# Graph network: edge messages, node update and three graph convolutions

A Trainium2 kernel in raw Bass, and a series of changes to it. Each change is traced through the code, then its result is given.

`setup` prepares weights, tables and branch flags, `message_pass` and `update_nodes` handle edges and nodes, and `convolve` runs once for each of three layers. In `convolve` the GPSIMD queue gathers the source rows of a super tile of 1024 edges into a ring of four slots, the vector engine builds the one-hot `pick`, the tensor engine multiplies into one of two PSUM slots `ps`, and the vector engine adds the 192-column window into `acc`. The flag `wide` selects a fallback that visits every 128-column window instead. Chunks of 512 columns are ended inside the loop where `ends_at` is set after a pair of super tiles, and the remaining ones after the loop where `late` is set. The semaphores `picked`, `summed`, `added`, `dst_free` and `rows_used` order the engines and the reuse of slots.

## The inputs

The reference program's inputs, by name, type and shape:

~~~text
x: float32 [12500, 128]
src: int32 [200000]
dst: int32 [200000]
edge_attr_64: float32 [200000, 64]
edge_weight1: float32 [200000, 1]
L0_gnn_u: float32 [8, 32]
L0_gnn_W1a: float32 [192, 128]
L0_gnn_b1a: float32 [128]
L0_gnn_W1b: float32 [128, 128]
L0_gnn_b1b: float32 [128]
L0_gnn_W2a: float32 [256, 128]
L0_gnn_b2a: float32 [128]
L0_gnn_W2b: float32 [128, 128]
L0_gnn_b2b: float32 [128]
L1_gnn_lin0_w: float32 [128, 128]
L1_gnn_lin0_b: float32 [128]
L1_gnn_lin1_w: float32 [128, 128]
L1_gnn_lin1_b: float32 [128]
L1_gnn_conv_w: float32 [3, 128, 128]
L1_gnn_conv_b: float32 [3, 128]
L1_gnn_bn_gamma: float32 [3, 128]
L1_gnn_bn_beta: float32 [3, 128]
L1_gnn_bn_mean: float32 [3, 128]
L1_gnn_bn_var: float32 [3, 128]
~~~

## The kernel

This version passes the check below. Parts that the changes do not touch are left out, as marked.

~~~python
from contextlib import ExitStack
import numpy as np
import concourse.bass as bass
from concourse import mybir
ALU = mybir.AluOpType
ACT = mybir.ActivationFunctionType
AXX = mybir.AxisListType.X
F32 = mybir.dt.float32
I32 = mybir.dt.int32
I16 = mybir.dt.int16
P = 128
FEATURES = 128
EDGE_FEATURES = 64
TILES = 8
EDGES = TILES * P
HALF = TILES // 2
CHUNK = 512
QUARTERS = CHUNK // P
LEAD = P - EDGE_FEATURES
WINDOW = LEAD + P
STEP = P
TABLES = 4
EPS = 1e-5
LAYERS = 3
GROUPS = [range(q, min(q + 3, TILES)) for q in range(0, TILES, 3)]
ZEROS = 1536
EARLY = 4
FEW = 3
RING = 4
def sizes(nodes, edges):
    chunks = -(-(nodes + 1 + WINDOW) // CHUNK)
    supers = -(-edges // EDGES)
    return (chunks + chunks % 2) * CHUNK, supers + -supers % RING
def build(nc, nodes, edges, ins, out):
    NP, SUPERS = sizes(nodes, edges)
    NCHUNK = NP // CHUNK
    ROWW = FEATURES + 1
    TROWS = NP + P
    p_table = nc.dram_tensor("p_table", [NP, FEATURES], F32, kind="Internal").ap()
    g_tables = [nc.dram_tensor(f"g_table{k}", [NP, FEATURES], F32, kind="Internal").ap() for k in range(2)]
    assert NP < 1 << 15
    index16 = nc.dram_tensor("index16", [SUPERS, 2, EDGES], I16, kind="Internal").ap()
    x1_rows = nc.dram_tensor("x1_rows", [NP, FEATURES], F32, kind="Internal").ap()
    dinv_row = nc.dram_tensor("dinv_row", [1, NP], F32, kind="Internal").ap()
    sums = [nc.dram_tensor(f"sums{k}", [TROWS, ROWW], F32, kind="Internal").ap() for k in range(TABLES)]
    whole = ExitStack()
    with whole:
        def sb(name, shape, dt=F32):
            return whole.enter_context(nc.sbuf_tensor(name, shape, dt))
        sem = lambda name: whole.enter_context(nc.semaphore(name))
# ... lines 51 to 94 left out
def setup(nc, t, ins, p_table, index16, sums, NP, NCHUNK, TROWS):
# ... lines 96 to 101 left out
    REST = 16 * (len(squares) + len(rows) + 3)
    SUPERS = index16.shape[0]
# ... lines 104 to 106 left out
    with ExitStack() as ctx:
        def sb(name, shape, dt=F32):
            return ctx.enter_context(nc.sbuf_tensor(name, shape, dt))
# ... lines 110 to 114 left out
        PAIRS = SUPERS // 2
# ... lines 116 to 120 left out
        ps = [ctx.enter_context(nc.psum_tensor(f"ps{b}", [P, QUARTERS, FEATURES], F32)) for b in range(2)]
        sem = lambda name: ctx.enter_context(nc.semaphore(name))
# ... lines 123 to 131 left out
        ps_w = ctx.enter_context(nc.psum_tensor("ps_w", [P, 2, FEATURES], F32))
        block = ctx.enter_context(nc.Block())
        @block.sync
        def _(sp):
            sp.dma_start(w1x[:, :], ins["W1a"][0:FEATURES, :]).then_inc(weights_in, 16)
            sp.dma_start(b1a_r[:, :], ins["b1a"].rearrange("(a n) -> a n", a=1).to_broadcast([P, FEATURES])).then_inc(weights_in, 16)
            for b in range(2):
                sp.sem_inc(stored[b], 16)
            with sp.Fori(0, NCHUNK // 2) as i:
                for b in range(2):
                    c = i * 2 + b
                    sp.wait_ge(multiplied, c + 1)
                    sp.dma_start(xc[:, b, :], ins["xT"][:, bass.ds(c * CHUNK, CHUNK)]).then_inc(x_in[b], 16)
        @block.gpsimd
        def _(pool):
            nc.gpsimd.memset(ident[:, :], 0.0).then_inc(made, 1)
            nc.gpsimd.memset(triangle[:, :], 1.0).then_inc(made, 1)
            nc.gpsimd.memset(ones[:, :], 1.0)
            nc.gpsimd.memset(t["eps"][:, :], EPS)
            pool.wait_ge(made, 2)
            nc.gpsimd.affine_select(out=ident[:, :], in_=ident[:, :], compare_op=ALU.not_equal, fill=1.0, base=0,
                                    pattern=[[-1, P]], channel_multiplier=1).then_inc(made, 1)
            nc.gpsimd.affine_select(out=triangle[:, :], in_=triangle[:, :], compare_op=ALU.is_ge, fill=0.0, base=0,
                                    pattern=[[-1, P]], channel_multiplier=1).then_inc(made, 1)
            nc.gpsimd.iota(t["iota_w"][:, :], pattern=[[1, WINDOW]], base=0, channel_multiplier=0,
                           allow_small_or_imprecise_dtypes=True).then_inc(made, 1)
            for j, offset in enumerate((-EDGE_FEATURES, LEAD, 0)):
                nc.gpsimd.iota(t["part_node"][:, j:j + 1], pattern=[[0, 1]], base=offset, channel_multiplier=1,
                               allow_small_or_imprecise_dtypes=True).then_inc(made, 1)
            nc.gpsimd.iota(t["starts"][:, :], pattern=[[STEP, NP // STEP]], base=0, channel_multiplier=0,
                           allow_small_or_imprecise_dtypes=True).then_inc(made, 1)
            nc.gpsimd.iota(t["spare"][:, :], pattern=[[0, 1]], base=NP, channel_multiplier=1,
                           allow_small_or_imprecise_dtypes=True).then_inc(made, 1)
            nc.gpsimd.iota(chunk_no[:, :], pattern=[[1, NCHUNK]], base=0, channel_multiplier=0,
                           allow_small_or_imprecise_dtypes=True).then_inc(made, 1)
            nc.gpsimd.iota(chunk_end[:, :], pattern=[[CHUNK, NCHUNK]], base=CHUNK, channel_multiplier=0,
                           allow_small_or_imprecise_dtypes=True).then_inc(made, 1)
            pool.wait_ge(cleared, 1)
            for j, (table, at, width) in enumerate(pieces):
                if j > EARLY:
                    pool.wait_ge(multiplied, 2 + (j - EARLY) * NCHUNK // (len(pieces) - EARLY))
                pool.dma_start(table.rearrange("(p a) c -> p (a c)", p=P)[:, at:at + width], dinv[:, 0:width]).then_inc(zeroed, 16)
            pool.wait_ge(steps, 6)
            nc.gpsimd.partition_all_reduce(most[:, :], beyond[:, :], P, bass.bass_isa.ReduceOp.max).then_inc(reduced, 1)
            pool.wait_ge(zeroed, 16 * len(pieces))
        @block.tensor
        def _(pe):
            pe.sem_inc(multiplied, 2)
            pe.wait_ge(weights_in, 32)
            with pe.Fori(0, NCHUNK // 2) as i:
                for b in range(2):
                    c = i * 2 + b
                    pe.wait_ge(x_in[b], (i + 1) * 16)
                    pe.wait_ge(biased, c + 1)
                    for q in range(QUARTERS):
                        last = nc.tensor.matmul(ps[b][:, q, :], xc[:, b, q * P:(q + 1) * P], w1x[:, :], start=True, stop=True)
                    last.then_inc(multiplied, 1)
            pe.wait_ge(bn, 1)
            nc.tensor.transpose(ps_w[:, 0, :], t["w1b"][:, :], ident[:, :])
            nc.tensor.transpose(ps_w[:, 1, :], t["b1b_r"][:, :], ident[:, :]).then_inc(turned, 1)
            pe.wait_ge(copied, 1)
            for j in range(2):
                last = nc.tensor.matmul(ps_w[:, j, :], turned_w[:, j, :], t["w2g"][:, :], start=True, stop=True)
            last.then_inc(joined, 1)
        @block.vector
        def _(dve):
            nc.vector.memset(dinv[:, 0:ZEROS], 0.0).then_inc(cleared, 1)
            dve.sem_inc(biased, 2)
            dve.wait_ge(dst_in, 32)
            nc.vector.tensor_tensor(place[:, :, :], dst_c[:, :, :], t["first"][:, :].unsqueeze(2).to_broadcast([P, SUPERS, TILES]),
                                    ALU.subtract).then_inc(steps, 1)
# ... lines 203 to 206 left out
            dve.wait_ge(steps, 3)
            nc.vector.tensor_scalar(ends[:, 2:3], ends[:, 0:1], -1.0, None, ALU.mult).then_inc(steps, 1)
            nc.vector.tensor_scalar(ends[:, 3:4], ends[:, 1:2], float(WINDOW - 1), None, ALU.subtract).then_inc(steps, 1)
            dve.wait_ge(steps, 5)
            nc.vector.tensor_tensor(beyond[:, :], ends[:, 2:3], ends[:, 3:4], ALU.max).then_inc(steps, 1)
            dve.wait_ge(made, 12)
            pair_first = t["first"][:, :].rearrange("p (n two) -> p n two", two=2)[:, 1:, 0]
            nc.vector.tensor_tensor(passed[:, :, :], pair_first.unsqueeze(2).to_broadcast([P, PAIRS - 1, NCHUNK]),
                                    chunk_end[:, :].unsqueeze(1).to_broadcast([P, PAIRS - 1, NCHUNK]), ALU.is_ge).then_inc(steps, 1)
            nc.vector.memset(full[:, 0:1], 0.0)
            nc.vector.tensor_tensor(drop[:, :], t["first"][:, 0:SUPERS - 1], t["first"][:, 1:], ALU.subtract).then_inc(steps, 1)
            dve.wait_ge(steps, 8)
            nc.vector.tensor_reduce(full[:, 1:PAIRS], passed[:, :, :], AXX, ALU.add).then_inc(steps, 1)
            nc.vector.tensor_reduce(worst[:, 0:1], drop[:, :], AXX, ALU.max).then_inc(steps, 1)
            dve.wait_ge(steps, 10)
            nc.vector.tensor_scalar(full[:, PAIRS:], full[:, PAIRS - 1:PAIRS], 0.0, None, ALU.add).then_inc(steps, 1)
            dve.wait_ge(steps, 11)
            nc.vector.tensor_tensor(more[:, :], full[:, 1:], full[:, 0:PAIRS], ALU.subtract).then_inc(steps, 1)
            nc.vector.tensor_scalar(t["chunk_at"][:, :], full[:, 0:PAIRS], 0.0, None, ALU.add)
            dve.wait_ge(steps, 12)
            nc.vector.tensor_reduce(worst[:, 1:2], more[:, :], AXX, ALU.max).then_inc(steps, 1)
            for j, (_, count) in enumerate(rounds):
                dve.wait_ge(index_in, 32 * j + 32)
                if j > 0:
                    dve.wait_ge(index_stored, 16 * j)
                nc.vector.tensor_scalar(short_index[0:count, :, :], whole_index[0:count, :, :], 0.0, None, ALU.add).then_inc(shortened, 1)
            nc.vector.memset(dinv[:, ZEROS:], 0.0)
            conv_b, gamma, beta, mean, var = (t["cols"][:, 2 + LAYERS * j:2 + LAYERS * (j + 1)] for j in range(5))
            dve.wait_ge(bn, 1)
            nc.vector.reciprocal(t["bn_d"][:, :], t["bn_t"][:, :]).then_inc(bn, 1)
            dve.wait_ge(bn, 2)
            nc.vector.tensor_tensor(t["bn_s"][:, :], t["bn_d"][:, :], gamma, ALU.mult).then_inc(bn, 1)
            nc.vector.tensor_tensor(t["bn_t"][:, :], conv_b, mean, ALU.subtract).then_inc(bn, 1)
            dve.wait_ge(bn, 4)
            nc.vector.tensor_tensor(t["bn_d"][:, :], t["bn_t"][:, :], t["bn_s"][:, :], ALU.mult).then_inc(bn, 1)
            dve.wait_ge(bn, 5)
            nc.vector.tensor_tensor(t["bn_b"][:, :], t["bn_d"][:, :], beta, ALU.add)
            dve.wait_ge(weights_in, 32)
            with dve.Fori(0, NCHUNK // 2) as i:
                for b in range(2):
                    c = i * 2 + b
                    dve.wait_ge(multiplied, c + 3)
                    dve.wait_ge(stored[b], (i + 1) * 16)
                    nc.vector.tensor_tensor(pr[:, b, :, :], ps[b][:, :, :],
                                            b1a_r[:, :].unsqueeze(1).to_broadcast([P, QUARTERS, FEATURES]),
                                            ALU.add).then_inc(biased, 1)
            dve.wait_ge(reduced, 1)
            nc.vector.tensor_scalar(t["wide"][:, :], most[:, :], 0.0, None, ALU.is_gt)
            dve.wait_ge(steps, 13)
            nc.vector.tensor_scalar(good[:, 0:1], most[:, :], 0.0, None, ALU.is_le).then_inc(steps, 1)
            nc.vector.tensor_scalar(good[:, 1:2], worst[:, 1:2], 1.0, None, ALU.is_le).then_inc(steps, 1)
            dve.wait_ge(steps, 15)
            nc.vector.scalar_tensor_tensor(out=early[:, :], in0=worst[:, 0:1], scalar=0.0, in1=good[:, 0:1],
                                           op0=ALU.is_le, op1=ALU.mult).then_inc(steps, 1)
            dve.wait_ge(steps, 16)
            nc.vector.tensor_tensor(early[:, :], early[:, :], good[:, 1:2], ALU.mult).then_inc(steps, 1)
            dve.wait_ge(steps, 17)
            nc.vector.tensor_scalar(t["ends_at"][:, :], more[:, :], early[:, 0:1], None, ALU.mult)
            nc.vector.tensor_tensor(worst[:, 0:1], full[:, PAIRS:], early[:, :], ALU.mult).then_inc(steps, 1)
            dve.wait_ge(steps, 18)
            nc.vector.tensor_scalar(t["late"][:, :], chunk_no[:, :], worst[:, 0:1], None, ALU.is_ge)
        @block.scalar
        def _(act):
            act.dma_start(dst_c[:, :, :].rearrange("p n t -> p (n t)"), ins["dst_cols"]).then_inc(dst_in, 16)
            act.dma_start(t["first"][:, :], ins["first"].to_broadcast([P, SUPERS])).then_inc(dst_in, 16)
            act.dma_start(t["cols"][:, :], ins["cols"]).then_inc(rest_in, 16)
            for j, (n, count) in enumerate(rounds):
                if j > 0:
                    act.wait_ge(shortened, j)
                for part, name in enumerate(("src_flat", "dst_flat")):
                    act.dma_start(whole_index[0:count, part, :], ins[name].rearrange("a (n e) -> (a n) e", e=EDGES)[n:n + count, :]).then_inc(index_in, 16)
                act.wait_ge(shortened, j + 1)
                act.dma_start(index16[n:n + count, :, :], short_index[0:count, :, :]).then_inc(index_stored, 16)
            for tile, source in squares:
                act.dma_start(tile[:, :], source).then_inc(rest_in, 16)
            for tile, name in rows:
                act.dma_start(tile[:, :], ins[name].rearrange("(a n) -> a n", a=1).to_broadcast([P, FEATURES])).then_inc(rest_in, 16)
            act.dma_start(t["conv"][:, :, :], ins["conv_w"].rearrange("l k n -> k l n")).then_inc(rest_in, 16)
            act.dma_start(t["first_i"][:, :], ins["first"]).then_inc(rest_in, 16)
            act.wait_ge(rest_in, REST)
            act.wait_ge(made, 12)
            nc.scalar.activation(t["bn_t"][:, :], t["cols"][:, 2 + 4 * LAYERS:2 + 5 * LAYERS], ACT.Sqrt,
                                 bias=t["eps"][:, 0:1]).then_inc(bn, 1)
            with act.Fori(0, NCHUNK // 2) as i:
                for b in range(2):
                    c = i * 2 + b
                    act.wait_ge(biased, c + 3)
                    act.dma_start(p_table[bass.ds(c * CHUNK, CHUNK), :].rearrange("(q p) n -> p q n", p=P),
                                  pr[:, b, :, :]).then_inc(stored[b], 16)
            act.wait_ge(turned, 1)
            nc.scalar.activation(turned_w[:, :, :], ps_w[:, :, :], ACT.Copy).then_inc(copied, 1)
            act.wait_ge(joined, 1)
            nc.scalar.activation(t["w1g"][:, :], ps_w[:, 0, :], ACT.Copy)
            nc.scalar.activation(t["b1g_r"][:, :], ps_w[:, 1, :], ACT.Copy)
            for b in range(2):
                act.wait_ge(stored[b], 16 * (NCHUNK // 2 + 1))
            act.wait_ge(index_stored, 16 * len(rounds))
def each_way(eng, t, program):
    flag = eng.value_load(t["wide"][0:1, 0:1], min_val=0, max_val=1)
    with eng.If(flag):
        program(True)
    with eng.Else():
        program(False)
def visits(eng, wide, n, slot, windows, carrier):
    if not wide:
        yield n, slot, None
        return
    eng.sem_inc(carrier, 1)
    with eng.Fori(0, windows // 2) as v:
        for s in range(2):
            yield n * windows + v * 2 + s, s, v * 2 + s
def message_pass(nc, t, ins, p_table, index16, sums, SUPERS):
    dinv, ident, ones = t["dinv"], t["ident"], t["ones"]
    NP = dinv.shape[1]
    WINDOWS = NP // STEP
    carrier = t["carrier"]
    with ExitStack() as ctx:
        def sb(name, shape, dt=F32):
            return ctx.enter_context(nc.sbuf_tensor(name, shape, dt))
# ... lines 326 to 344 left out
        ps_rows = [ctx.enter_context(nc.psum_tensor(f"ps_rows{h}", [P, HALF, FEATURES], F32)) for h in range(2)]
        ps_total = [ctx.enter_context(nc.psum_tensor(f"ps_total{g}", [P, len(group), FEATURES + 1], F32)) for g, group in enumerate(GROUPS)]
        ps_degree = ctx.enter_context(nc.psum_tensor("ps_degree", [P, WINDOW], F32))
        sem = lambda name: ctx.enter_context(nc.semaphore(name))
# ... lines 349 to 359 left out
        CREDIT = 4
        block = ctx.enter_context(nc.Block())
        @block.sync
        def _(sp):
            def program(wide):
                with sp.Fori(0, SUPERS // 2) as i:
                    for b in range(2):
                        n = i * 2 + b
                        sp.wait_ge(index_free, n + 1)
                        sp.dma_start(index_b[:, b, :, :], index16[bass.ds(n, 1), :, :].to_broadcast([P, 2, EDGES])).then_inc(index_in[b], 16)
                        sp.dma_start(src_c[:, b, :], ins["src_cols"][:, bass.ds(n * TILES, TILES)]).then_inc(index_in[b], 16)
                        sp.wait_ge(attr_free, n + 1)
                        sp.dma_start(mixed[0:EDGE_FEATURES, b, :], ins["attrT"][:, bass.ds(n * EDGES, EDGES)]).then_inc(attr_in[b], 16)
                        for m, s, w in visits(sp, wide, n, b, WINDOWS, carrier):
                            base = w * STEP if wide else sp.value_load(t["first_i"][0:1, bass.ds(n, 1)], min_val=0, max_val=NP - WINDOW)
                            sp.wait_ge(visited, m * 2 + 2)
                            if not wide:
                                sp.dma_start(mixed_w[lead, s, :], p_table[bass.ds(base, LEAD), :]).then_inc(window_in[s], 16)
                            sp.dma_start(window[:, s, :], p_table[bass.ds(base if wide else base + LEAD, P), :]).then_inc(window_in[s], 16)
            for b in range(2):
                sp.dma_start(mixed_w[0:EDGE_FEATURES, b, :], ins["W1a"][FEATURES:, :]).then_inc(weights_in, 16)
            each_way(sp, t, program)
        @block.vector
        def _(dve):
            def pick_out(wide, n, m, s, b, w):
                if wide:
                    nc.vector.tensor_scalar(nodes_w[:, s, 1:2], t["part_node"][:, 2:3], t["starts"][:, bass.ds(w, 1)], None, ALU.add).then_inc(nodes_ready, 1)
                else:
                    nc.vector.tensor_scalar(nodes_w[:, s, :], t["part_node"][:, 0:2], t["first"][:, bass.ds(n, 1)], None, ALU.add).then_inc(nodes_ready, 1)
                dve.wait_ge(nodes_ready, m + 1)
                dve.wait_ge(visited, m * 2 + 2)
                if not wide:
                    nc.vector.tensor_scalar(mixed[lead, s, :], index_b[lead, b, 1, :], nodes_w[lead, s, 0:1], 0.0, ALU.is_equal, ALU.add,
                                            accum_out=degree_c[lead, s, 0:1]).then_inc(picks_ready, 1)
                nc.vector.tensor_scalar(pick[:, s, :], index_b[:, b, 1, :], nodes_w[:, s, 1:2], 0.0, ALU.is_equal, ALU.add,
                                        accum_out=degree_c[:, s, 1:2]).then_inc(picks_ready, 1)
            def spread_degrees(wide, m, s):
                dve.wait_ge(picks_ready, m + 1 if wide else m * 2 + 2)
                if not wide:
                    nc.vector.tensor_scalar(degree_lead[lead, s, :], ident[lead, lead], degree_c[lead, s, 0:1], None, ALU.mult).then_inc(degree_ready, 1)
                nc.vector.tensor_scalar(degree_main[:, s, :], ident[:, :], degree_c[:, s, 1:2], None, ALU.mult).then_inc(degree_ready, 1)
            def compare_sources(n, b):
                nc.vector.tensor_scalar(source[:, :], src_c[:, b, :], 0.0, None, ALU.add).then_inc(steps, 1)
                nc.vector.tensor_scalar(offset[:, :], src_c[:, b, :], -1.0, t["spare"][:, 0:1], ALU.mult, ALU.add).then_inc(steps, 1)
                dve.wait_ge(steps, n * 3 + 2)
                for q in range(TILES):
# ... lines 406 to 408 left out
            def find_targets(n, b):
                dve.wait_ge(same_ready, n + 1)
                nc.vector.scalar_tensor_tensor(out=moved[:, :], in0=rank[:, :], scalar=1.0, in1=offset[:, :],
                                               op0=ALU.is_gt, op1=ALU.mult).then_inc(steps, 1)
                dve.wait_ge(steps, n * 3 + 3)
                dve.wait_ge(total_free, n + 1)
# ... lines 415 to 420 left out
            def program(wide):
                with dve.Fori(0, SUPERS // 2) as i:
                    for b in range(2):
                        n = i * 2 + b
                        dve.wait_ge(index_in[b], (i + 1) * 32)
                        if not wide:
                            pick_out(wide, n, n, b, b, None)
                            spread_degrees(wide, n, b)
                        else:
                            dve.wait_ge(attr_free, n + 1)
                        compare_sources(n, b)
                        find_targets(n, b)
                        for m, s, w in visits(dve, wide, n, b, WINDOWS, carrier):
                            if wide:
                                pick_out(wide, n, m, s, b, w)
                                spread_degrees(wide, m, s)
                                add_degrees(wide, m, w * STEP)
                        dve.wait_ge(target_ready, n + 1)
                        dve.sem_inc(index_free, 1)
                        if not wide:
                            add_degrees(wide, n, dve.value_load(t["first_i"][0:1, bass.ds(n, 1)], min_val=0, max_val=NP - WINDOW))
# ... lines 442 to 504 left out
        def _(act):
            def program(wide):
                with act.Fori(0, SUPERS // 2) as i:
                    for b in range(2):
                        n = i * 2 + b
                        for h in range(2):
                            last = (n + 1) * WINDOWS - 1 if wide else n
                            act.wait_ge(visited, last * 2 + CREDIT + h + 1)
                            nc.scalar.activation(rows[:, b, h * HALF:(h + 1) * HALF, 0:FEATURES], ps_rows[h][:, :, :], ACT.Relu).then_inc(rows_ready, 1)
                        act.wait_ge(total_free, n + 1)
                        for g, group in enumerate(GROUPS):
                            act.wait_ge(total_done, n * len(GROUPS) + g + 1)
                            nc.scalar.activation(total[:, b, group[0]:group[-1] + 1, :], ps_total[g][:, :, :], ACT.Copy).then_inc(total_ready, 1)
            act.sem_inc(rows_ready, 2)
            act.sem_inc(total_ready, len(GROUPS))
            each_way(act, t, program)
        @block.gpsimd
        def _(pool):
            nc.gpsimd.memset(rows[:, :, :, FEATURES:], 1.0).then_inc(ones_ready, 1)
            pool.sem_inc(total_free, 1)
            for k in range(TABLES):
                pool.dma_start(sums[k][NP + P - 1:, 0:1], ones[0:1, 0:1]).then_inc(added[k], 16)
            with pool.Fori(0, SUPERS // 2) as i:
                for b in range(2):
                    n = i * 2 + b
                    pool.wait_ge(target_ready, n + 1)
                    for q in range(TILES):
                        k = q % TABLES
                        for g, group in enumerate(GROUPS):
                            if q == group[0]:
                                pool.wait_ge(total_ready, (n + 1) * len(GROUPS) + g + 1)
                        pool.wait_ge(added[k], (n * (TILES // TABLES) + q // TABLES) * 16 + 16)
                        pool.sem_inc(total_free if q == TABLES - 1 else issued, 1)
                        pool.indirect_dma_start(sums[k], bass.IndirectOffsetOnAxis(ap=target[:, b, q:q + 1], axis=0),
                                                total[:, b, q, :], None, compute_op=ALU.add).then_inc(added[k], 16)
            for k in range(TABLES):
                pool.wait_ge(added[k], SUPERS * (16 * TILES // TABLES) + 16)
def degree_roots(nc, degree, row):
    with ExitStack() as ctx:
        spread = ctx.enter_context(nc.sbuf_tensor("spread", [P, degree.shape[1] // P], F32))
        moved, rooted = ctx.enter_context(nc.semaphore("degrees_moved")), ctx.enter_context(nc.semaphore("rooted"))
# ... lines 546 to 548 left out
        def _(sp):
            sp.dma_start(row, degree[0:1, :]).then_inc(moved, 16)
            sp.wait_ge(moved, 16)
            sp.dma_start(spread[:, :], over_partitions).then_inc(moved, 16)
            sp.wait_ge(rooted, 2)
            sp.dma_start(over_partitions, spread[:, :]).then_inc(moved, 16)
            sp.wait_ge(moved, 48)
        @block.scalar
        def _(act):
            act.wait_ge(moved, 32)
            nc.scalar.activation(spread[:, :], spread[:, :], ACT.Sqrt, bias=1.0).then_inc(rooted, 1)
        @block.vector
        def _(dve):
            dve.wait_ge(rooted, 1)
            nc.vector.reciprocal(spread[:, :], spread[:, :]).then_inc(rooted, 1)
# ... lines 564 to 579 left out
def update_nodes(nc, t, ins, sums, dinv_row, x1_rows, g_table, NCHUNK):
# ... lines 581 to 584 left out
    with ExitStack() as ctx:
        def sb(name, shape, dt=F32):
            return ctx.enter_context(nc.sbuf_tensor(name, shape, dt))
# ... lines 588 to 598 left out
        pa, pb, po, pt, pl, pc, pd = (ctx.enter_context(nc.psum_tensor(x, spread, F32)) for x in ("pa", "pb", "po", "pt", "pl", "pc", "pd"))
        flat = lambda ps: ps[:, :, :].rearrange("p q n -> p (q n)")
        sem = lambda name: ctx.enter_context(nc.semaphore(name))
# ... lines 602 to 610 left out
        def _(sp):
            def step(k, live):
                if live(0):
                    c, b, _ = live(0)
                    at = bass.ds(c * CHUNK, CHUNK)
                    sp.wait_ge(summed, c + 1)
                    sp.wait_ge(pair23, c + 1)
                    for j in range(TABLES):
                        sp.dma_start(part[:, b, j, :, :], sums[j][at, :].rearrange("(q p) n -> p q n", p=P)).then_inc(part_in[b], 16)
                    sp.wait_ge(mid_ready, c + 1)
                    sp.wait_ge(biased, c + 1)
                    sp.sem_inc(carrier, 1)
                    sp.dma_start(dinv[:, at], dinv_row[:, at].to_broadcast([P, CHUNK])).then_inc(x_in[b], 16)
                    sp.dma_start(x_cols[:, b, :], ins["xT"][:, at]).then_inc(x_in[b], 16)
                    sp.dma_start(x_rows[:, b, :, :], ins["x"][at, :].rearrange("(q p) n -> p q n", p=P)).then_inc(x_in[b], 16)
            pipeline(sp, NCHUNK, 4, step)
        @block.gpsimd
        def _(pool):
            def step(k, live):
                if live(0):
                    c, b, used = live(0)
                    pool.wait_ge(part_in[b], used * 16 * TABLES + 16 * TABLES)
                    pool.wait_ge(summed, c + 2)
                    nc.gpsimd.tensor_tensor(total01[:, :, :], part[:, b, 0, :, :], part[:, b, 1, :, :], ALU.add).then_inc(pair01, 1)
                    nc.gpsimd.tensor_tensor(total23[:, :, :], part[:, b, 2, :, :], part[:, b, 3, :, :], ALU.add).then_inc(pair23, 1)
                    pool.wait_ge(x_in[b], used * 48 + 48)
                    pool.wait_ge(res_ready, c + 1)
                    nc.gpsimd.tensor_tensor(x_bias[:, b, :, :], x_rows[:, b, :, :], t["b2b_r"][:, :].unsqueeze(1).to_broadcast(spread),
                                            ALU.add).then_inc(biased, 1)
            pool.sem_inc(pair23, 2)
            pool.sem_inc(biased, 2)
            pipeline(pool, NCHUNK, 4, step)
        @block.vector
        def _(dve):
            def step(k, live):
# ... lines 646 to 668 left out
                if live(0):
                    c, b, _ = live(0)
                    dve.wait_ge(summed, c + 3)
                    nc.vector.tensor_scalar(count[:, 0, :], total[:, b, :, FEATURES], 1.0, None, ALU.max).then_inc(clipped, 1)
                    nc.vector.tensor_scalar(count[:, 2, :], total[:, b, :, FEATURES], 1.0, None, ALU.min).then_inc(clipped, 1)
                    dve.wait_ge(clipped, c * 2 + 2)
                    nc.vector.reciprocal(count[:, 1, :], count[:, 0, :]).then_inc(inverted, 1)
                    dve.wait_ge(inverted, c + 1)
                    for tile, j in ((scale_d, 1), (some_d, 2)):
                        nc.vector.tensor_tensor(tile[:, b, :, :], ident[:, :].unsqueeze(1).to_broadcast(spread),
                                                count[:, j, :].unsqueeze(2).to_broadcast(spread), ALU.mult).then_inc(diagonals, 1)
                if live(1):
                    c, b, _ = live(1)
# ... lines 682 to 733 left out
        def _(act):
            def step(k, live):
# ... lines 736 to 759 left out
                if live(3):
                    c, b, used = live(3)
                    act.wait_ge(projected, c + 1)
                    nc.scalar.activation(acc[:, bass.ds(c * CHUNK, CHUNK)], flat(pd), ACT.Copy).then_inc(acc_ready, 1)
                    act.wait_ge(g_stored[b], used * 16 + 16)
                    nc.scalar.activation(g_rows[:, b, :, :], pc[:, :, :], ACT.Copy).then_inc(g_ready, 1)
# ... lines 766 to 806 left out
def convolve(nc, t, ins, g_table, g_next, x1_rows, out, SUPERS, NCHUNK, layer, sems, chunk_sems):
    acc = t["acc"]
    NP = acc.shape[1]
    WINDOWS = NP // STEP
    carrier = t["carrier"]
    with ExitStack() as ctx:
        def sb(name, shape, dt=F32):
            return ctx.enter_context(nc.sbuf_tensor(f"{name}{layer}", shape, dt))
# ... lines 815 to 818 left out
        ps = [ctx.enter_context(nc.psum_tensor(f"gps{layer}_{b}", [P, WINDOW], F32)) for b in range(2)]
        src_in, dst_in, rows_in = sems["src_in"], sems["dst_in"], sems["rows_in"]
        dst_free, rows_used, placed, picked, added, summed, issued = (
            sems[x] for x in "dst_free rows_used placed picked acc_added summed gathers_issued".split())
        done = layer * SUPERS
        if layer + 1 < LAYERS:
            chunk_end = project_steps(nc, t, ctx, sb, g_next, layer, layer * NCHUNK, chunk_sems)
        else:
            chunk_end = finish_steps(nc, t, ctx, sb, x1_rows, out)
        block = ctx.enter_context(nc.Block())
        def in_turn(eng, wide, super_tile, end):
            with eng.Fori(0, SUPERS // RING) as i:
                for r in range(RING):
                    super_tile(i, r)
                    if r % 2 == 1 and not wide:
                        pair = i * (RING // 2) + r // 2
                        with eng.If(eng.value_load(t["ends_at"][0:1, bass.ds(pair, 1)], min_val=0, max_val=1)):
                            end(eng.value_load(t["chunk_at"][0:1, bass.ds(pair, 1)], min_val=0, max_val=NCHUNK - 1))
            def end_late(low, high):
                with eng.Fori(low, high) as c:
                    with eng.If(eng.value_load(t["late"][0:1, bass.ds(c, 1)], min_val=0, max_val=1)):
                        end(c)
            many = NCHUNK - FEW
            with eng.If(eng.value_load(t["late"][0:1, many - 1:many], min_val=0, max_val=1)):
                end_late(0, many)
            end_late(many, NCHUNK)
        @block.sync
        def _(sp):
            with sp.Fori(0, SUPERS // RING) as i:
                for r in range(RING):
                    n = i * RING + r + done
                    at = bass.ds((i * RING + r) * TILES, TILES)
                    sp.wait_ge(rows_used, n + 1)
                    sp.dma_start(src_c[:, r, :], ins["src_cols"][:, at]).then_inc(src_in[r], 16)
                    sp.wait_ge(dst_free, n + 1)
                    sp.dma_start(dst_c[:, r % 2, :], ins["dst_cols"][:, at]).then_inc(dst_in[r % 2], 16)
        @block.gpsimd
        def _(pool):
            with pool.Fori(0, SUPERS // RING) as i:
                for r in range(RING):
                    pool.wait_ge(src_in[r], (i + done // RING + 1) * 16)
                    pool.sem_inc(issued, 1)
                    for q in range(TILES):
                        pool.indirect_dma_start(rows[:, r, q, :], None, g_table,
                                                bass.IndirectOffsetOnAxis(ap=src_c[:, r, q:q + 1], axis=0)).then_inc(rows_in[r], 16)
        @block.vector
        def _(dve):
            def pick_out(local, m, s, b, w):
                dve.wait_ge(summed, m + 1)
                start, span = (t["first"][:, bass.ds(local, 1)], WINDOW) if w is None else (t["starts"][:, bass.ds(w, 1)], STEP)
                nc.vector.tensor_tensor(place[:, s, :], dst_c[:, b, :], start.to_broadcast([P, TILES]), ALU.subtract).then_inc(placed, 1)
                dve.wait_ge(placed, m + 1)
                for q in range(TILES):
                    last = nc.vector.tensor_scalar(pick[:, s, q, 0:span], t["iota_w"][:, 0:span], place[:, s, q:q + 1], None, ALU.is_equal)
                last.then_inc(picked, 1)
            def add_sums(m, s, base, span):
                dve.wait_ge(summed, m + 3)
                dve.wait_ge(added, m + 2)
                nc.vector.tensor_tensor(acc[:, bass.ds(base, span)], acc[:, bass.ds(base, span)], ps[s][:, 0:span], ALU.add).then_inc(added, 1)
            def program(wide):
                def start(i, r):
                    dve.wait_ge(dst_in[r % 2], (i * (RING // 2) + done // 2 + r // 2 + 1) * 16)
                    if not wide:
                        local = i * RING + r
                        pick_out(local, local + done, r % 2, r % 2, None)
                        dve.sem_inc(dst_free, 1)
                def super_tile(i, r):
                    local = i * RING + r
                    n = local + done
                    if wide:
                        start(i, r)
                        for m, s, w in visits(dve, wide, n, r % 2, WINDOWS, carrier):
                            pick_out(local, m, s, r % 2, w)
                            add_sums(m, s, w * STEP, STEP)
                        dve.sem_inc(dst_free, 1)
                    else:
                        for ahead in ((0, 1) if r == 0 else (r + 1,) if r + 1 < RING else ()):
                            start(i, ahead)
                        add_sums(n, r % 2, dve.value_load(t["first_i"][0:1, bass.ds(local, 1)], min_val=0, max_val=NP - WINDOW), WINDOW)
                    if wide or r % 2 == 1:
                        dve.wait_ge(added, (n + 1) * WINDOWS + 2 if wide else n + 3)
                        dve.sem_inc(carrier, 1)
                in_turn(dve, wide, super_tile, lambda c: chunk_end["vector"](dve, c))
            if layer == 0:
                dve.sem_inc(dst_free, 2)
            each_way(dve, t, program)
        @block.tensor
        def _(pe):
            def program(wide):
                span = STEP if wide else WINDOW
                def super_tile(i, r):
                    n, b = i * RING + r + done, r % 2
                    pe.wait_ge(rows_in[r], (i + done // RING + 1) * 16 * TILES)
                    for m, s, w in visits(pe, wide, n, b, WINDOWS, carrier):
                        pe.wait_ge(picked, m + 1)
                        pe.wait_ge(added, m + 1)
                        for q in range(TILES):
                            last = nc.tensor.matmul(ps[s][:, 0:span], rows[:, r, q, :], pick[:, s, q, 0:span], start=(q == 0), stop=(q == TILES - 1))
                        last.then_inc(summed, 1)
                    last_visit = (n + 1) * WINDOWS - 1 if wide else n
                    pe.wait_ge(summed, last_visit + 3)
                    pe.sem_inc(rows_used, 1)
                in_turn(pe, wide, super_tile, lambda c: chunk_end["tensor"](pe, c))
            if layer == 0:
                pe.sem_inc(summed, 2)
                pe.sem_inc(rows_used, RING)
                pe.sem_inc(added, 2)
            each_way(pe, t, program)
        @block.scalar
        def _(act):
            chunk_end["start"](act)
            with act.Fori(0, NCHUNK) as c:
                chunk_end["scalar"](act, c)
            chunk_end["stores"](act)
def project_semaphores(sem):
    return {x: sem(x + "_p") for x in "scaled h_ready hs_ready projected g_ready acc_ready g_stored".split()}
def project_steps(nc, t, ctx, sb, g_table, layer, done, sems):
# ... lines 936 to 938 left out
    pr = ctx.enter_context(nc.psum_tensor(f"pr{layer}", spread, F32))
    pc = ctx.enter_context(nc.psum_tensor(f"pc{layer}", [P, CHUNK], F32))
    scaled, h_ready, hs_ready, projected, g_ready, acc_ready, g_stored = (
        sems[x] for x in "scaled h_ready hs_ready projected g_ready acc_ready g_stored".split())
    def vector(dve, c):
        at, n = bass.ds(c * CHUNK, CHUNK), c + done
        nc.vector.tensor_tensor(t_c[:, :], acc[:, at], dinv[:, at], ALU.mult).then_inc(scaled, 1)
        dve.wait_ge(h_ready, n + 1)
        nc.vector.tensor_tensor(hs_c[:, :], h_c[:, :], dinv[:, at], ALU.mult).then_inc(hs_ready, 1)
        dve.wait_ge(projected, n + 1)
        nc.vector.tensor_scalar(acc[:, at], pc[:, :], 0.0, None, ALU.add).then_inc(acc_ready, 1)
    def tensor(pe, c):
        n = c + done
# ... lines 952 to 955 left out
    def scalar(act, c):
# ... lines 957 to 963 left out
        act.wait_ge(g_ready, n + 2)
        act.dma_start(g_table[bass.ds(c * CHUNK, CHUNK), :].rearrange("(q p) n -> p q n", p=P), g_rows[:, :, :]).then_inc(g_stored, 16)
    def start(act):
        if layer == 0:
            act.sem_inc(g_stored, 16)
            act.sem_inc(g_ready, 1)
            act.sem_inc(acc_ready, 1)
    def stores(act):
        act.wait_ge(g_stored, (done + acc.shape[1] // CHUNK + 1) * 16)
    return {"vector": vector, "tensor": tensor, "scalar": scalar, "stores": stores, "start": start}
def finish_steps(nc, t, ctx, sb, x1_rows, out):
# ... lines 975 to 980 left out
    ps = ctx.enter_context(nc.psum_tensor("ps_f", spread, F32))
    x1_in, stored, scaled, h_ready, biased, lined, res_ready, stat, stat_seen, mom, dev_ready, inv_ready, shift_ready, y_ready = (
        ctx.enter_context(nc.semaphore(f"{x}_f")) for x in
        "x1_in stored scaled h_ready biased lined res_ready stat stat_seen mom dev_ready inv_ready shift_ready y_ready".split())
    def vector(dve, c):
        at = bass.ds(c * CHUNK, CHUNK)
        nc.vector.tensor_tensor(t_c[:, :], acc[:, at], dinv[:, at], ALU.mult).then_inc(scaled, 1)
        dve.wait_ge(x1_in, c * 16 + 16)
        nc.vector.tensor_tensor(x1_bias[:, :, :], x1[:, :, :], t["lin1b_r"][:, :].unsqueeze(1).to_broadcast(spread), ALU.add).then_inc(biased, 1)
# ... lines 990 to 998 left out
        nc.vector.scalar_tensor_tensor(out=shift[:, :], in0=moments[:, :, 0], scalar=-1.0, in1=inv[:, :],
                                       op0=ALU.mult, op1=ALU.mult).then_inc(shift_ready, 1)
        dve.wait_ge(shift_ready, c + 1)
        dve.sem_inc(stat_seen, 1)
# ... lines 1003 to 1007 left out
    def scalar(act, c):
        act.dma_start(x1[:, :, :], x1_rows[bass.ds(c * CHUNK, CHUNK), :].rearrange("(q p) n -> p q n", p=P)).then_inc(x1_in, 16)
        act.wait_ge(scaled, c + 1)
        nc.scalar.activation(h_c[:, :], t_c[:, :], ACT.Relu, bias=t["bn_b"][:, layer:layer + 1],
# ... lines 1012 to 1019 left out
        act.wait_ge(y_ready, c * QUARTERS + QUARTERS + 1)
        act.dma_start(out[bass.ds(c * CHUNK, CHUNK), :].rearrange("(q p) n -> p q n", p=P), y[:, :, :]).then_inc(stored, 16)
    def start(act):
        act.sem_inc(stored, 16)
        act.sem_inc(y_ready, 1)
# ... lines 1025 to 1028 left out
def kernel(**inputs):
# ... lines 1030 to 1033 left out
    NP, SUPERS = sizes(nodes, edges)
    EP = SUPERS * EDGES
# ... lines 1036 to 1050 left out
    ins = {k[3:]: nc.dram_tensor(k, v.shape, mybir.dt.from_np(v.dtype), kind="ExternalInput").ap() for k, v in arrays.items()}
    out = nc.dram_tensor("out", (NP, FEATURES), F32, kind="ExternalOutput").ap()
# ... lines 1053 to 1056 left out
~~~

## The check

Each version is built for the chip and then run in the instruction-level simulator with its race detector on. The run must end, and the outputs must be finite and agree with the reference within bounds. A version can fail by a data race (a PSUM bank conflict among them), a semaphore race, a deadlock, NaN or inf, wrong values, a read of memory that it has not written, or a refusal by the build. The simulator fills memory that was never written with NaN and refuses most reads of bytes that still belong to an earlier tile.

## Change 1, to the kernel above

~~~diff
--- before.py
+++ after.py
@@ -25,7 +25,6 @@
 GROUPS = [range(q, min(q + 3, TILES)) for q in range(0, TILES, 3)]
 ZEROS = 1536
 EARLY = 4
-FEW = 3
 RING = 4
 def sizes(nodes, edges):
     chunks = -(-(nodes + 1 + WINDOW) // CHUNK)
@@ -834,14 +833,9 @@
                         pair = i * (RING // 2) + r // 2
                         with eng.If(eng.value_load(t["ends_at"][0:1, bass.ds(pair, 1)], min_val=0, max_val=1)):
                             end(eng.value_load(t["chunk_at"][0:1, bass.ds(pair, 1)], min_val=0, max_val=NCHUNK - 1))
-            def end_late(low, high):
-                with eng.Fori(low, high) as c:
-                    with eng.If(eng.value_load(t["late"][0:1, bass.ds(c, 1)], min_val=0, max_val=1)):
-                        end(c)
-            many = NCHUNK - FEW
-            with eng.If(eng.value_load(t["late"][0:1, many - 1:many], min_val=0, max_val=1)):
-                end_late(0, many)
-            end_late(many, NCHUNK)
+            with eng.Fori(0, NCHUNK) as c:
+                with eng.If(eng.value_load(t["late"][0:1, bass.ds(c, 1)], min_val=0, max_val=1)):
+                    end(c)
         @block.sync
         def _(sp):
             with sp.Fori(0, SUPERS // RING) as i:
@@ -876,28 +870,17 @@
                 dve.wait_ge(added, m + 2)
                 nc.vector.tensor_tensor(acc[:, bass.ds(base, span)], acc[:, bass.ds(base, span)], ps[s][:, 0:span], ALU.add).then_inc(added, 1)
             def program(wide):
-                def start(i, r):
-                    dve.wait_ge(dst_in[r % 2], (i * (RING // 2) + done // 2 + r // 2 + 1) * 16)
+                def super_tile(i, r):
+                    local, b = i * RING + r, r % 2
+                    n = local + done
+                    dve.wait_ge(dst_in[b], (i * (RING // 2) + done // 2 + r // 2 + 1) * 16)
+                    for m, s, w in visits(dve, wide, n, b, WINDOWS, carrier):
+                        pick_out(local, m, s, b, w)
+                        if wide:
+                            add_sums(m, s, w * STEP, STEP)
+                    dve.sem_inc(dst_free, 1)
                     if not wide:
-                        local = i * RING + r
-                        pick_out(local, local + done, r % 2, r % 2, None)
-                        dve.sem_inc(dst_free, 1)
-                def super_tile(i, r):
-                    local = i * RING + r
-                    n = local + done
-                    if wide:
-                        start(i, r)
-                        for m, s, w in visits(dve, wide, n, r % 2, WINDOWS, carrier):
-                            pick_out(local, m, s, r % 2, w)
-                            add_sums(m, s, w * STEP, STEP)
-                        dve.sem_inc(dst_free, 1)
-                    else:
-                        for ahead in ((0, 1) if r == 0 else (r + 1,) if r + 1 < RING else ()):
-                            start(i, ahead)
-                        add_sums(n, r % 2, dve.value_load(t["first_i"][0:1, bass.ds(local, 1)], min_val=0, max_val=NP - WINDOW), WINDOW)
-                    if wide or r % 2 == 1:
-                        dve.wait_ge(added, (n + 1) * WINDOWS + 2 if wide else n + 3)
-                        dve.sem_inc(carrier, 1)
+                        add_sums(n, b, dve.value_load(t["first_i"][0:1, bass.ds(local, 1)], min_val=0, max_val=NP - WINDOW), WINDOW)
                 in_turn(dve, wide, super_tile, lambda c: chunk_end["vector"](dve, c))
             if layer == 0:
                 dve.sem_inc(dst_free, 2)
~~~

The change ends late chunks in one loop over all of `NCHUNK`, makes the vector engine call `pick_out` for each super tile in turn instead of one ahead, and drops its `added` wait and `carrier` increment after the sums. Two things are to be checked: whether `dst_free` rises only after `pick_out` has read `dst_c`, and whether the last `add_sums` write to `acc` has landed before `chunk_end["vector"]` reads it.

`pick_out` reads `dst_c[:, b, :]` in one instruction, the subtraction into `place`, which carries `.then_inc(placed, 1)`. `dve.wait_ge(placed, m + 1)` follows it, and `dve.sem_inc(dst_free, 1)` stands after the `visits` loop, behind that wait for every visit. The read is complete when the slot is handed back.

`added` starts at 2 from `pe.sem_inc(added, 2)` and gains 1 as each `add_sums` completes. On the narrow path m equals n, so the add of super tile n has landed at n + 3. The remaining wait, `dve.wait_ge(added, m + 2)`, stands before that add and covers only tiles through n - 1.

After an odd `r`, `in_turn` loads `ends_at`, branches, and `vector` of `project_steps` opens by reading 512 columns of `acc[:, at]` with no wait. An odd tile whose 192-column window starts below that chunk's end has just written into it. The Trainium skill's page "VectorE: DVE Perf Modes" states that issue order does not make a same-engine read after write safe, so this read of `acc` races with the add.

Verdict: it fails with a data race.

Result: the version failed with a data race.

~~~text
RaceCondition: Single-core race (core 0)
READ(acc) without proper synchronization with prior op WRITE(acc) which is DVE instruction #4455, but this READ is only synchronized with DVE instructions through #4454.
Prior Instruction I-3440 : DVE TensorTensor out=[dt.float32@acc_set:R[DVE_tmp_3443][[13312, 128], [1, 192]]] in=[dt.float32@acc_set:R[DVE_tmp_3443][[13312, 128], [1, 192]], dt.float32@gps0_1_set:[[192, 128], [1, 192]]] op=AluOpType.add  update:S[acc_added]++1
Current Instruction I-3471 : DVE TensorTensor out=[dt.float32@t_c0_set:[[512, 128], [1, 512]]] in=[dt.float32@acc_set:R[DVE_tmp_3476][[13312, 128], [1, 512]], dt.float32@dinv_set:R[DVE_tmp_3478][[13312, 128], [1, 512]]] op=AluOpType.mult  update:S[scaled_p]++1
~~~

## Change 2, to the kernel above

~~~diff
--- before.py
+++ after.py
@@ -25,7 +25,6 @@
 GROUPS = [range(q, min(q + 3, TILES)) for q in range(0, TILES, 3)]
 ZEROS = 1536
 EARLY = 4
-FEW = 3
 RING = 4
 def sizes(nodes, edges):
     chunks = -(-(nodes + 1 + WINDOW) // CHUNK)
@@ -834,14 +833,9 @@
                         pair = i * (RING // 2) + r // 2
                         with eng.If(eng.value_load(t["ends_at"][0:1, bass.ds(pair, 1)], min_val=0, max_val=1)):
                             end(eng.value_load(t["chunk_at"][0:1, bass.ds(pair, 1)], min_val=0, max_val=NCHUNK - 1))
-            def end_late(low, high):
-                with eng.Fori(low, high) as c:
-                    with eng.If(eng.value_load(t["late"][0:1, bass.ds(c, 1)], min_val=0, max_val=1)):
-                        end(c)
-            many = NCHUNK - FEW
-            with eng.If(eng.value_load(t["late"][0:1, many - 1:many], min_val=0, max_val=1)):
-                end_late(0, many)
-            end_late(many, NCHUNK)
+            with eng.Fori(0, NCHUNK) as c:
+                with eng.If(eng.value_load(t["late"][0:1, bass.ds(c, 1)], min_val=0, max_val=1)):
+                    end(c)
         @block.sync
         def _(sp):
             with sp.Fori(0, SUPERS // RING) as i:
@@ -876,25 +870,17 @@
                 dve.wait_ge(added, m + 2)
                 nc.vector.tensor_tensor(acc[:, bass.ds(base, span)], acc[:, bass.ds(base, span)], ps[s][:, 0:span], ALU.add).then_inc(added, 1)
             def program(wide):
-                def start(i, r):
-                    dve.wait_ge(dst_in[r % 2], (i * (RING // 2) + done // 2 + r // 2 + 1) * 16)
+                def super_tile(i, r):
+                    local, b = i * RING + r, r % 2
+                    n = local + done
+                    dve.wait_ge(dst_in[b], (i * (RING // 2) + done // 2 + r // 2 + 1) * 16)
+                    for m, s, w in visits(dve, wide, n, b, WINDOWS, carrier):
+                        pick_out(local, m, s, b, w)
+                        if wide:
+                            add_sums(m, s, w * STEP, STEP)
+                    dve.sem_inc(dst_free, 1)
                     if not wide:
-                        local = i * RING + r
-                        pick_out(local, local + done, r % 2, r % 2, None)
-                        dve.sem_inc(dst_free, 1)
-                def super_tile(i, r):
-                    local = i * RING + r
-                    n = local + done
-                    if wide:
-                        start(i, r)
-                        for m, s, w in visits(dve, wide, n, r % 2, WINDOWS, carrier):
-                            pick_out(local, m, s, r % 2, w)
-                            add_sums(m, s, w * STEP, STEP)
-                        dve.sem_inc(dst_free, 1)
-                    else:
-                        for ahead in ((0, 1) if r == 0 else (r + 1,) if r + 1 < RING else ()):
-                            start(i, ahead)
-                        add_sums(n, r % 2, dve.value_load(t["first_i"][0:1, bass.ds(local, 1)], min_val=0, max_val=NP - WINDOW), WINDOW)
+                        add_sums(n, b, dve.value_load(t["first_i"][0:1, bass.ds(local, 1)], min_val=0, max_val=NP - WINDOW), WINDOW)
                     if wide or r % 2 == 1:
                         dve.wait_ge(added, (n + 1) * WINDOWS + 2 if wide else n + 3)
                         dve.sem_inc(carrier, 1)
~~~

The change ends late chunks in one loop over all of `NCHUNK` and makes the vector engine call `pick_out` for each super tile in turn, keeping the `added` wait after the sums. Two things are to be checked: whether the `added` wait covers every `acc` write that `chunk_end["vector"]` reads, and whether the `picked`, `summed` and `added` waits still let the vector and tensor engines advance together.

`added` begins at 2 from `pe.sem_inc(added, 2)` and gains 1 as each `add_sums` completes. On the narrow path `visits` yields one m equal to n, so n + 1 landed adds give n + 3, the value awaited. On the wide path the last m is `(n + 1) * WINDOWS - 1`, which gives `(n + 1) * WINDOWS + 2`, again the value awaited. `in_turn` ends chunks after odd `r` or after the loop, whose last `r` is 3, and the wait stands at every odd `r`. All adds are in `acc` before a chunk end reads it.

`summed` also starts at 2, so visit m leaves it at m + 3. `pick_out` asks for m + 1, which is visit m - 2, the previous user of slot s, and then raises `picked` to m + 1. The tensor engine asks for that and for `added` at m + 1, met by the add of m - 2. Its last matmul gives the m + 3 that `add_sums` awaits; the m + 2 asked of `added` is the add of m - 1. Each of these waits names an earlier step, so they form no circle.

Verdict: it passes the check.

Result: the version passed the check.

## Change 3, to the kernel above

~~~diff
--- before.py
+++ after.py
@@ -834,14 +834,9 @@
                         pair = i * (RING // 2) + r // 2
                         with eng.If(eng.value_load(t["ends_at"][0:1, bass.ds(pair, 1)], min_val=0, max_val=1)):
                             end(eng.value_load(t["chunk_at"][0:1, bass.ds(pair, 1)], min_val=0, max_val=NCHUNK - 1))
-            def end_late(low, high):
-                with eng.Fori(low, high) as c:
-                    with eng.If(eng.value_load(t["late"][0:1, bass.ds(c, 1)], min_val=0, max_val=1)):
-                        end(c)
-            many = NCHUNK - FEW
-            with eng.If(eng.value_load(t["late"][0:1, many - 1:many], min_val=0, max_val=1)):
-                end_late(0, many)
-            end_late(many, NCHUNK)
+            with eng.Fori(0, NCHUNK) as c:
+                with eng.If(eng.value_load(t["late"][0:1, bass.ds(c, 1)], min_val=0, max_val=1)):
+                    end(c)
         @block.sync
         def _(sp):
             with sp.Fori(0, SUPERS // RING) as i:
~~~

The change replaces the guarded pair of `end_late` loops in `in_turn` with one loop over all of `NCHUNK` that tests `late` for each chunk. Two things are to be checked: whether the vector and tensor engines end the same chunks, each once and in the order that the scalar engine's loop expects, and whether the `added` wait before the loop covers the `acc` bytes that `chunk_end["vector"]` reads.

`in_turn` is one function that both engines call, so vector and tensor test the same flags. `late` is `chunk_no` compared by `ALU.is_ge` with one number L, stored in `worst[:, 0:1]` as `full[:, PAIRS:]` times `early`: clear below L, set from L on. With `early` 1, the starts never fall and `more` is 0 or 1; pairs with 1 end chunk `full[p]`, which gives 0, 1, up to L - 1. The new loop then ends L to `NCHUNK - 1`. With `early` 0, `ends_at` is all 0, L is 0 and the loop ends every chunk. Both cases give each chunk once, ascending, as in `with act.Fori(0, NCHUNK) as c:`.

`sizes` rounds `SUPERS` up to a multiple of 4, so the last super tile has `r` = 3 and passes the `added` wait. Starting from 2, n + 3 is reached when all n + 1 narrow adds have completed; `(n + 1) * WINDOWS + 2` is the wide total. Inside the loop, `vector` of `project_steps` writes only its own 512 columns of `acc`, apart from those that the next chunk reads. The bytes are covered.

Verdict: it passes the check.

Result: the version passed the check.

## Change 4, on top of change 2

~~~diff
--- before.py
+++ after.py
@@ -25,6 +25,7 @@
 GROUPS = [range(q, min(q + 3, TILES)) for q in range(0, TILES, 3)]
 ZEROS = 1536
 EARLY = 4
+FEW = 3
 RING = 4
 def sizes(nodes, edges):
     chunks = -(-(nodes + 1 + WINDOW) // CHUNK)
@@ -833,9 +834,14 @@
                         pair = i * (RING // 2) + r // 2
                         with eng.If(eng.value_load(t["ends_at"][0:1, bass.ds(pair, 1)], min_val=0, max_val=1)):
                             end(eng.value_load(t["chunk_at"][0:1, bass.ds(pair, 1)], min_val=0, max_val=NCHUNK - 1))
-            with eng.Fori(0, NCHUNK) as c:
-                with eng.If(eng.value_load(t["late"][0:1, bass.ds(c, 1)], min_val=0, max_val=1)):
-                    end(c)
+            def end_late(low, high):
+                with eng.Fori(low, high) as c:
+                    with eng.If(eng.value_load(t["late"][0:1, bass.ds(c, 1)], min_val=0, max_val=1)):
+                        end(c)
+            many = NCHUNK - FEW
+            with eng.If(eng.value_load(t["late"][0:1, many - 1:many], min_val=0, max_val=1)):
+                end_late(0, many)
+            end_late(many, NCHUNK)
         @block.sync
         def _(sp):
             with sp.Fori(0, SUPERS // RING) as i:
@@ -881,9 +887,6 @@
                     dve.sem_inc(dst_free, 1)
                     if not wide:
                         add_sums(n, b, dve.value_load(t["first_i"][0:1, bass.ds(local, 1)], min_val=0, max_val=NP - WINDOW), WINDOW)
-                    if wide or r % 2 == 1:
-                        dve.wait_ge(added, (n + 1) * WINDOWS + 2 if wide else n + 3)
-                        dve.sem_inc(carrier, 1)
                 in_turn(dve, wide, super_tile, lambda c: chunk_end["vector"](dve, c))
             if layer == 0:
                 dve.sem_inc(dst_free, 2)
~~~

The change splits the late-chunk loop of `in_turn` into two ranges, the first behind a test of `late` at `many - 1`, and removes the vector engine's `added` wait and `carrier` increment after the sums. Two things are to be checked: whether the two ranges end every late chunk exactly once, and whether the last `add_sums` write to `acc` is complete before `chunk_end["vector"]` reads it.

`late` comes from one comparison: `chunk_no`, counting 0 to `NCHUNK - 1`, against the single number in `worst[:, 0:1]`. The flags are clear below it and set from it on. The ranges `end_late(0, many)` and `end_late(many, NCHUNK)` meet at `NCHUNK - 3` without overlap, and each chunk is still tested by its own `If`. A clear flag at `many - 1` leaves only clear flags in the skipped range. Every late chunk is ended once.

On the narrow path, a super tile n with odd `r` runs `add_sums`, which waits until `added` is n + 2. Since `added` starts at 2, that proves the adds through n - 1. The add of tile n then writes 192 columns of `acc` and would bring `added` to n + 3, a value the vector engine now awaits nowhere before the chunk end. `in_turn` branches on `ends_at`, and `vector` of `project_steps` multiplies `acc[:, at]` by `dinv` at once. Where the window starts below the chunk's end, the 512 columns read include columns of that open add. By the Trainium skill's page "VectorE: DVE Perf Modes", same-engine order does not protect such a read; it is a race on `acc`.

Verdict: it fails with a data race.

Result: the version failed with a data race.

~~~text
RaceCondition: Single-core race (core 0)
READ(acc) without proper synchronization with prior op WRITE(acc) which is DVE instruction #4455, but this READ is only synchronized with DVE instructions through #4454.
Prior Instruction I-3492 : DVE TensorTensor out=[dt.float32@acc_set:R[DVE_tmp_3495][[13312, 128], [1, 192]]] in=[dt.float32@acc_set:R[DVE_tmp_3495][[13312, 128], [1, 192]], dt.float32@gps0_1_set:[[192, 128], [1, 192]]] op=AluOpType.add  update:S[acc_added]++1
Current Instruction I-3523 : DVE TensorTensor out=[dt.float32@t_c0_set:[[512, 128], [1, 512]]] in=[dt.float32@acc_set:R[DVE_tmp_3528][[13312, 128], [1, 512]], dt.float32@dinv_set:R[DVE_tmp_3530][[13312, 128], [1, 512]]] op=AluOpType.mult  update:S[scaled_p]++1
~~~

## Change 5, on top of change 2

~~~diff
--- before.py
+++ after.py
@@ -25,6 +25,7 @@
 GROUPS = [range(q, min(q + 3, TILES)) for q in range(0, TILES, 3)]
 ZEROS = 1536
 EARLY = 4
+FEW = 3
 RING = 4
 def sizes(nodes, edges):
     chunks = -(-(nodes + 1 + WINDOW) // CHUNK)
@@ -833,9 +834,14 @@
                         pair = i * (RING // 2) + r // 2
                         with eng.If(eng.value_load(t["ends_at"][0:1, bass.ds(pair, 1)], min_val=0, max_val=1)):
                             end(eng.value_load(t["chunk_at"][0:1, bass.ds(pair, 1)], min_val=0, max_val=NCHUNK - 1))
-            with eng.Fori(0, NCHUNK) as c:
-                with eng.If(eng.value_load(t["late"][0:1, bass.ds(c, 1)], min_val=0, max_val=1)):
-                    end(c)
+            def end_late(low, high):
+                with eng.Fori(low, high) as c:
+                    with eng.If(eng.value_load(t["late"][0:1, bass.ds(c, 1)], min_val=0, max_val=1)):
+                        end(c)
+            many = NCHUNK - FEW
+            with eng.If(eng.value_load(t["late"][0:1, many - 1:many], min_val=0, max_val=1)):
+                end_late(0, many)
+            end_late(many, NCHUNK)
         @block.sync
         def _(sp):
             with sp.Fori(0, SUPERS // RING) as i:
~~~

The change splits the late-chunk loop of `in_turn` into two ranges, entering the first only when `late` is set at `many - 1`. Two things are to be checked: whether a clear `late` at `many - 1` means that no earlier chunk is late, and whether the vector and tensor engines still end every chunk once, in the order that the scalar engine's loop over `NCHUNK` expects.

`setup` writes `late` with `ALU.is_ge` between `chunk_no[:, :]`, an iota of 0 to `NCHUNK - 1`, and one number L in `worst[:, 0:1]`. Chunk c is late exactly when c is at least L. A clear flag at `many - 1` therefore means L is at least `many`, and chunks 0 to `many - 1` are all clear. The skipped range holds nothing to end.

L is `full[:, PAIRS:]` times `early`. With `early` 1, `more` is 0 or 1 per pair and `full` starts at 0, so the pairs end chunks 0 to L - 1 in order through `chunk_at`. With `early` 0, `ends_at` is 0 throughout and L is 0. The two ranges then run from 0 to `NCHUNK - 4` and from `NCHUNK - 3` to `NCHUNK - 1`, both ascending and disjoint, with the flag tested per chunk, so L to `NCHUNK - 1` follow once each.

Vector and tensor share `in_turn` and load the same flags. Their sequence equals that of `with act.Fori(0, NCHUNK) as c:`, and the `added` wait at `r` = 3 still stands before both ranges.

Verdict: it passes the check.

Result: the version passed the check.
